# A change to a kernel

A Trainium2 kernel in raw Bass. Each change is traced through the code before it is run; then its result is given, and at the end why.

## The inputs

From the reference program:

~~~python
kernel_name = 'mk_adaln_d1_jaxref_r4_91c680'
~~~

The reference program's inputs, by name, type and shape:

~~~text
L0_attn_x: float32 [16, 512, 256]
L0_attn_Wq: float32 [512, 256]
L0_attn_Wkv_down: float32 [64, 256]
L0_attn_Wk_up: float32 [512, 64]
L0_attn_Wv_up: float32 [512, 64]
L0_attn_Wo: float32 [256, 512]
L0_ffn_Wr: float32 [256, 8]
L0_ffn_br: float32 [8]
L0_ffn_W1: float32 [8, 256, 1024]
L0_ffn_b1: float32 [8, 1024]
L0_ffn_W2: float32 [8, 1024, 256]
L0_ffn_b2: float32 [8, 256]
L0_ffn_gamma: float32 [256]
L0_ffn_beta: float32 [256]
L0_ffn_token_mask: int32 [4, 512]
L0_c: float32 [16, 256]
L0_wmod: float32 [256, 1536]
~~~

## The kernel

This version passes the check below. Parts that the changes do not touch are left out, as marked.

~~~python
import math
from contextlib import ExitStack
import concourse.bass as bass
from concourse import mybir
F32, F32R = mybir.dt.float32, mybir.dt.float32r
U32, I32 = mybir.dt.uint32, mybir.dt.int32
ALU, ACT, AX = mybir.AluOpType, mybir.ActivationFunctionType, mybir.AxisListType
P = 128
NB, T, D = 16, 512, 256
H, R = 8, 64
KC = D // P
TC = T // P
NT = NB * T
NCH = NT // P
E, F = 8, 1024
CAP = -(-NT * 5 // (E * 4))
BLK = 256
# ... lines 18 to 20 left out
class Stream:
    def __init__(self, sem, per, step, base):
        self.sem, self.per, self.step, self.base = sem, per, step, base
    def done(self, ins):
        ins.then_inc(self.sem, self.step)
    def wait(self, eng, b, k):
        value = b * (self.per * self.step) + (k + 1) * self.step + self.base
        if not isinstance(value, int) or value > self.base:
            eng.wait_ge(self.sem, value)
# ... lines 30 to 37 left out
        self.sem, self.parity = sem, parity
    def done(self, ins):
        ins.then_inc(self.sem, 16)
    def wait(self, eng, b):
        eng.wait_ge(self.sem, b * 8 + (16 - 8 * self.parity))
class Chain:
    def __init__(self, eng, sem):
        self.eng, self.sem, self.n = eng, sem, 0
# ... lines 46 to 49 left out
def hi_lo_matmul(eng, out, lhs, rhs, first=True, last=True):
    eng.matmul(out, lhs[0], rhs[0], start=first, stop=False)
    eng.matmul(out, lhs[0], rhs[1], start=False, stop=False)
    return eng.matmul(out, lhs[1], rhs[0], start=False, stop=last)
def build_program(nc, ap, out):
    top = ExitStack()
    with top:
        def sb(name, shape, dt=F32, ctx=top):
            return ctx.enter_context(nc.sbuf_tensor(name, shape, dt))
        def sem(name, ctx=top):
            return ctx.enter_context(nc.semaphore(name))
        PS = top.enter_context(nc.psum_tensor("PS", [P, 8, 512], F32))
        h2_dram = nc.dram_tensor("h2_rows", [NT + SPARES, D + E], F32).ap()
        acc_dram = nc.dram_tensor("acc_rows", [NT + SPARES, D], F32).ap()
        mod_dram = nc.dram_tensor("mod_rows", [NB, 5, D], F32).ap()
        m = dict(PS=PS, h2_dram=h2_dram, acc_dram=acc_dram, mod_dram=mod_dram)
        m["X1"] = sb("X1", [P, NCH, D])
        m["IDENT"] = sb("IDENT", [P, P])
        m["LOGITS"] = sb("LOGITS", [P, NCH, E])
        m["SAME"] = sb("SAME", [P, P])
        with ExitStack() as attn:
            def sba(name, shape, dt=F32):
                return sb(name, shape, dt, attn)
            for k, shape, dt in (
# ... lines 74 to 76 left out
                    ("EPSC", [P, 2 * TC], F32), ("HALF", [P, 2 * TC], F32), ("ONE5", [P, 2 * TC], F32), ("NEG1", [P, 2 * TC], F32),
                    ("WR", [P, KC, E], F32), ("BR", [P, E], F32),
                    ("SA", [P, KC, NB], F32), ("CA1", [P, KC, NB], F32),
                    ("K2", [P, 2, T], F32R), ("Q2", [P, H, T], F32R),
                    ("V1", [P, 2, TC, R], F32), ("ONE", [P, R], F32)):
# ... lines 82 to 99 stand in the diff
    PS, IDENT, X1, LOGITS = m["PS"], m["IDENT"], m["X1"], m["LOGITS"]
    AH, AL, DH, DL, GH, GL, WR, BR = (m[k] for k in ("AH", "AL", "DH", "DL", "GH", "GL", "WR", "BR"))
    x_rows = ap["L0_attn_x"].rearrange("b (c p) n -> p (b c) n", p=P)
    NHI, NLO = sb("NHI", [P, KC, T], F32R), sb("NLO", [P, KC, T], F32R)
    MODB = sb("MODB", [P, 4, D])
    K1, K2 = sb("K1", [P, 2, T], F32R), m["K2"]
    V1, ONE = m["V1"], m["ONE"]
    Q1, Q2 = sb("Q1", [P, H, T], F32R), m["Q2"]
    NMAX, MROW = sb("NMAX", [P, 2, 2 * TC]), sb("MROW", [2 * TC, P], F32R)
    PF, SF = sb("PF", [P, 2 * TC, T]), sb("SF", [P, 2, 2, T])
    SPAN = (NB - 4) * TC * D
    def late(offset, *shape, rows=P):
        size = math.prod(shape)
        assert offset + size <= SPAN
        flat = X1[0:rows, 4 * TC:NCH, :].rearrange("p c n -> p (c n)")[:, offset:offset + size]
        if len(shape) == 2:
            return flat.rearrange("p (j n) -> p j n", j=shape[0])
        return flat
    WQ, WK, WD = late(0, H, D, rows=R), late(2048, H, R, rows=R), late(2560, D, rows=R)
    C, SG, ST = late(2816, D, rows=NB), late(3072, D, rows=NB), late(3328, KC, NB)
    DIFF, DIFM = late(3360, P).bitcast(I32), late(3488, P).bitcast(I32)
    WM, WO, WV = late(3616, KC, 6 * D), late(6688, KC, H * R), late(7712, H // 2, R)
    WOT, GB, MR = late(8224, H // 2, D), late(9248, 2, D, rows=NB), late(9760, 5, D, rows=NB)
    MA = late(11040, 2, D, rows=NB)
    ZERO = MODB[:, :, :].rearrange("p j n -> p (j n)")[:, 0:D + E]
    silu_ps = PS[:, 0, 0:KC * NB].rearrange("p (k b) -> p k b", k=KC)
    modt_ps = PS[:, 1, 0:4 * NB].rearrange("p (j b) -> p j b", j=4)
# ... lines 127 to 135 left out
    XF, RDEN = sb("XF", [P, T]), sb("RDEN", [P, T // 32])
    XH, XL = sb("XH", [P, H // 2, T], F32R), sb("XL", [P, H // 2, T], F32R)
    XN1, H2 = sb("XN1", [P, TC, D]), sb("H2", [P, TC, D])
    LTF = sb("LTF", [P, T])
    YT = sb("YT", [P, 2, D])
    NF, H2T = sb("NF", [P, KC, T]), sb("H2T", [P, TC, KC, P])
# ... lines 142 to 146 left out
    def S(name, per, step=1, base=1):
        streams.append(Stream(sem(name), per, step, base))
        return streams[-1]
    s_st, s_mx = S("st", UNITS), S("mx", UNITS)
    s_pv, s_den, s_sum = S("pv", TC * (H // 2)), S("den", H // 2), S("sum", (TC - 1) * H)
    s_mt, s_q, s_proj, s_n1t, s_lat, s_vt, s_h2t, s_lg = (
        S("mt", H // 2), S("q", 4), S("proj", TC), S("n1t", KC), S("lat", 1), S("vt", 1), S("h2t", TC), S("lg", 1))
    s_exp, s_qhi, s_latc, s_v, s_nf = S("exp", UNITS), S("qhi", 16), S("latc", 3), S("vv", 1), S("nf", KC)
    s_xn1, s_xn2, s_h2c, s_xhi, s_mrow = S("xn1", TC), S("xn2", TC), S("h2c", TC), S("xhi", H // 2), S("mrow", H // 2)
    s_mred, s_x, s_qlo, s_nhi, s_klo = S("mred", UNITS), S("x", 4 * (H // 2)), S("qlo", 8), S("nhi", KC), S("klo", 1)
    s_y, s_x1, s_lgc = S("y", TC), S("x1", TC), S("lgc", 1)
    s_xlo = S("xlo", H // 2)
    NORM_OPS = 9
    s_stat = [S("stat1", 2 * TC), S("stat2", 2 * TC)]
    s_norm = S("norm", NORM_OPS)
    s_hmul, s_hadd, s_gbb, s_nlo = S("hmul", TC), S("hadd", TC), S("gbb", TC), S("nlo", KC)
    s_xin = m["s_xin"]
    s_modin = [PairStream(sem(f"modin{j}"), j) for j in range(2)]
    s_mdma, m["s_h2out"] = S("mdma", H // 2, 16), S("h2out", 2, 16)
# ... lines 166 to 197 left out
    FREED = {"mrow": (s_mrow, 1, 0), "proj": (s_y, 1, 0), "q": (s_qlo, 2, 1), "n1t": (s_nf, 1, 0), "lat": (s_klo, 1, 0),
# ... lines 199 to 202 left out
    def exists(b):
        return not isinstance(b, int) or 0 <= b < NB
    def job_bank(job):
        return PS[:, 6 + banks[job], :]
    def final(b):
        return isinstance(b, int) and b == NB - 1
# ... lines 209 to 212 left out
    def wait_job_bank(eng, b, job):
        at = ORDER.index(job) - 1
        while True:
# ... lines 216 to 219 left out
            if banks[kind, idx, off] == banks[job] and exists(bb):
                stream, each, last = FREED[kind]
                stream.wait(eng, bb, idx * each + last)
# ... lines 223 to 226 left out
    def batches(eng, body, first=3, looped=NB - 6):
        only = bass.OrderedEngineSet([eng.engine])
        for b in range(-2, first):
            body(b, b % 2)
        with nc.Fori(0, looped // 2, engines=only, hint_back_edge=True) as i:
            for j in range(2):
                body(i * 2 + (first + j), (first + j) % 2)
        for b in range(first + looped, NB + 2):
            body(b, b % 2)
    with nc.Block() as block:
        @block.sync
        def _(sp):
# ... lines 239 to 252 left out
            for j, name in enumerate(("L0_ffn_gamma", "L0_ffn_beta")):
                sp.dma_start(GB[:, j, :], ap[name].partition_broadcast(NB)).then_inc(s_gb, 16)
# ... lines 255 to 287 left out
        @block.gpsimd
        def _(pool):
            pool.memset(IDENT[:, :], 0.0).then_inc(s_id, 1)
            pool.wait_ge(s_id, 1)
            pool.affine_select(out=IDENT[:, :], in_=IDENT[:, :], compare_op=ALU.not_equal, fill=1.0, base=0,
# ... lines 293 to 302 left out
            def norm_scale(b):
# ... lines 304 to 306 left out
                cols, k, st = slice(0 if new else TC, 2 * TC if old else TC), scale_of(b), s_norm
                mean, var = MV[:, cols, 0], MV[:, cols, 1]
                v, y, t, nmr = (x[:, cols] for x in (NV, NY, NTMP, NB1))
                eps, half, one5, neg1 = (x[:, cols] for x in (EPSC, HALF, ONE5, NEG1))
# ... lines 311 to 347 left out
            def body(b, par):
                for n in range(UNITS):
# ... lines 350 to 358 left out
                    for job in [x for x in ORDER if x[0] == "n1t" and (at_slot(x) + LAG["n1t"]) % UNITS == n]:
                        idx, jb = job[1], b + job[2]
                        if exists(jb):
                            s_nhi.wait(pool, jb, idx)
                            s_q.wait(pool, jb - 1, 3)
                            s_nlo.done(pool.tensor_tensor(NLO[:, idx, :], NF[:, idx, :], NHI[:, idx, :].bitcast(F32),
                                                          ALU.subtract))
                    if n % 8 == (XH_AT + 1) % 8:
                        xb, p = unit(b, n - XH_AT - 1)
                        p = p // 8
                        if exists(xb) and not (final(xb) and p == H // 2 - 1):
                            s_xhi.wait(pool, xb, p)
                            s_proj.wait(pool, xb - 1, TC - 1)
                            s_xlo.done(pool.tensor_tensor(XL[:, p, :], XF[:, :], XH[:, p, :].bitcast(F32), ALU.subtract))
# ... lines 373 to 386 left out
            s_xn2.wait(pool, NB - 1, TC - 1)
            for c in range(TC):
                add_beta(NB - 1, c)
        @block.scalar
        def _(act):
# ... lines 392 to 394 left out
            for j in range(2):
                act.activation(DH[:, :, j * R:(j + 1) * R], wdt_ps, ACT.Copy).then_inc(s_aset, 1)
            act.activation(C[:, 0:1], C[:, 1:2], ACT.Exp)
            def body(b, par):
                for n in range(UNITS):
                    at = (b, n) if isinstance(b, int) else None
                    if at == (-1, 8):
                        act.wait_ge(s_pset, A_DONE)
                        for k in range(KC):
                            act.activation(AH[:, k, :], PS[:, 4 + k, :], ACT.Copy, scale=float(R) ** -0.5).then_inc(s_aset, 1)
                        act.wait_ge(s_dset, SA_DONE)
                    if at == (-1, 12):
                        act.wait_ge(s_pset, WOT_T)
                        for j in range(2):
                            act.activation(WOT[:, 2 * j:2 * j + 2, :], PS[:, 3 * j, :].rearrange("p (j n) -> p j n", j=2),
                                           ACT.Copy).then_inc(s_aset, 1)
                    if at == (-1, 13):
                        act.wait_ge(s_pset, G_DONE)
                        for j in range(2):
                            act.activation(GH[:, 2 * j:2 * j + 2, :], PS[:, 3 * j, :].rearrange("p (j n) -> p j n", j=2),
                                           ACT.Copy).then_inc(s_aset, 1)
                    if at == (-1, 26):
                        act.wait_ge(s_pset, MODS)
                        for j, raw in ((0, PS[0:NB, 1, 0:D]), (2, PS[0:NB, 1, D:2 * D]), (1, PS[0:NB, 0, 0:D]), (4, PS[0:NB, 0, D:2 * D])):
                            act.activation(MR[:, j, :], raw, ACT.Copy).then_inc(s_aset, 1)
# ... lines 420 to 424 left out
                    for job, odds in [(job, odds) for job in ORDER for odds, lag in ACTS.get(job[0], ()) if (at_slot(job) + lag) % UNITS == n]:
# ... lines 426 to 432 left out
                        if kind == "mrow":
                            s_mt.wait(act, jb, idx)
                            s_mdma.wait(act, jb, idx - 1)
                            s_mrow.done(act.activation(MROW[:, :], bank[0:2 * TC, 0:P], ACT.Copy))
                        elif kind == "q":
                            s_q.wait(act, jb, idx)
                            s_st.wait(act, jb - 1, 8 * idx + 7)
                            for odd in odds:
                                for half in range(2):
                                    s_qhi.done(act.activation(Q1[half * R:(half + 1) * R, 2 * idx + odd, :],
                                                              bank[odd * R:(odd + 1) * R, :], ACT.Copy))
                        elif kind == "lat":
                            s_lat.wait(act, jb, 0)
                            s_st.wait(act, jb - 2, UNITS - 1)
                            s_latc.done(act.activation(K1[0:R, jp, :], bank[0:R, :], ACT.Copy))
                            s_vt.wait(act, jb - 1, 0)
                            s_latc.done(act.activation(LTF[:, :], bank, ACT.Copy))
                            s_latc.wait(act, jb, 0)
                            s_latc.done(act.activation(K2[0:R, jp, :], K1[0:R, jp, :].bitcast(F32), ACT.Copy))
                        elif kind == "vt":
                            s_vt.wait(act, jb, 0)
                            s_pv.wait(act, jb - 2, TC * (H // 2) - 1)
                            s_v.done(act.activation(V1[:, jp, :, :],
                                                      bank.rearrange("p (c r) -> p c r", c=TC)[:, :, 0:R], ACT.Copy))
# ... lines 457 to 461 left out
                        elif kind == "h2t":
                            s_h2t.wait(act, jb, idx)
                            s_lg.wait(act, jb - 1, 0)
                            s_h2c.done(act.activation(H2T[:, idx, :, :], bank[:, 0:D].rearrange("p (k n) -> p k n", k=KC),
                                                      ACT.Copy))
                    for _, pb in due((OUT_AT,), b, n):
                        row = snap(act, pb * T)
# ... lines 469 to 471 left out
                        for dram in (m["h2_dram"], m["acc_dram"]):
                            rows = dram[bass.ds(row, T), 0:D].rearrange("(c p) n -> p c n", p=P)
# ... lines 474 to 485 left out
                    if n % 8 == XH_AT % 8:
                        xb, p = unit(b, n - XH_AT)
                        p = p // 8
                        if exists(xb):
                            s_x.wait(act, xb, 4 * p + 3)
                            s_proj.wait(act, xb - 1, TC - 1)
                            s_xhi.done(act.activation(XH[:, p, :], XF[:, :], ACT.Copy))
            batches(act, body)
        @block.vector
        def _(dve):
# ... lines 496 to 508 left out
            def normalise(b, n, place):
# ... lines 510 to 522 left out
                elif (part, place) == (1, 1):
                    s_x.wait(dve, xb, 4 * p + 1)
                    s_x.done(dve.transpose(XF[:, :], RDEN[:, :].unsqueeze(2).broadcast_to([P, T // 32, 32])))
# ... lines 526 to 529 left out
            def finish(b, n):
                p = H // 2 - 1
                if n + UNITS == XH_AT + 8 * p + 1:
                    s_xhi.wait(dve, b, p)
                    s_proj.wait(dve, b - 1, TC - 1)
                    s_xlo.done(dve.tensor_tensor(XL[:, p, :], XF[:, :], XH[:, p, :].bitcast(F32), ALU.subtract))
# ... lines 536 to 546 left out
            def low_keys():
                dve.wait_ge(s_aset, DH_DONE)
                for j in range(2):
                    chain(dve.tensor_tensor(DL[:, :, j * R:(j + 1) * R], wdt_ps, DH[:, :, j * R:(j + 1) * R].bitcast(F32), ALU.subtract))
            def low_queries():
                dve.wait_ge(s_aset, AH_DONE)
                for k in range(KC):
                    chain(dve.scalar_tensor_tensor(out=AL[:, k, :], in0=PS[:, 4 + k, :], scalar=float(R) ** -0.5,
                                                   in1=AH[:, k, :].bitcast(F32), op0=ALU.mult, op1=ALU.subtract))
            def low_outputs():
                dve.wait_ge(s_aset, GH_DONE)
                for j in range(2):
                    chain(dve.tensor_tensor(GL[:, 2 * j:2 * j + 2, :], PS[:, 3 * j, :].rearrange("p (j n) -> p j n", j=2),
                                            GH[:, 2 * j:2 * j + 2, :].bitcast(F32), ALU.subtract))
# ... lines 561 to 575 left out
            def body(b, par):
                pb, pp, nb = b - 1, 1 - par, b + 2
                for n in range(UNITS):
# ... lines 579 to 609 left out
                    for job in [x for x in ORDER if (at_slot(x) + LAG[x[0]]) % UNITS == n]:
# ... lines 611 to 616 left out
                        if kind == "q":
                            for odd in range(2):
                                s_qhi.wait(dve, jb, 4 * idx + 2 * odd + 1)
                                h = 2 * idx + odd
                                s_qlo.done(dve.tensor_tensor(Q2[0:R, h, :], bank[odd * R:(odd + 1) * R, :],
                                                             Q1[odd * R:(odd + 1) * R, h, :].bitcast(F32), ALU.subtract))
# ... lines 623 to 636 left out
                        elif kind == "lat":
                            s_latc.wait(dve, jb, 1)
                            s_klo.done(dve.tensor_tensor(K1[R:P, jp, :], bank[R:P, :], K1[0:R, jp, :].bitcast(F32), ALU.subtract))
# ... lines 640 to 657 left out
        @block.tensor
        def _(pe):
            def project(b, job, pairs):
                rows = slice(job[1] * P, (job[1] + 1) * P)
# ... lines 662 to 667 left out
            for k in range(KC):
                last = pe.transpose(silu_ps[:, k, :], SG[:, k * P:(k + 1) * P], IDENT[0:NB, 0:NB])
# ... lines 670 to 677 left out
            for k in range(KC):
                last = pe.transpose(wdt_ps[:, k, :], WD[:, k * P:(k + 1) * P], IDENT[0:R, 0:R])
# ... lines 680 to 684 left out
            def modulation(j):
                for k in range(KC):
                    last = pe.matmul(PS[0:NB, 1 - j, :], ST[:, k, :], WM[:, k, 2 * (j + 1) * D:2 * (j + 2) * D],
                                     start=(k == 0), stop=(k == KC - 1))
                return last
            def output_rows():
                pe.wait_ge(s_wo, 32)
                pe.wait_ge(s_dset, SA_DONE)
                for j in range(H // 2):
                    for k in range(KC):
                        last = pe.transpose(pair_ps(j)[:, k * P:(k + 1) * P], WO[:, k, j * P:(j + 1) * P], IDENT[:, :])
                last.then_inc(s_pset, 1)
            def value_outputs():
                pe.wait_ge(s_aset, WOT_DONE)
                for j in range(H // 2):
                    for odd in range(2):
                        rows = slice(odd * R, (odd + 1) * R)
                        last = pe.matmul(pair_ps(j)[rows, :], WV[rows, j, :], WOT[rows, j, :], start=True, stop=True)
                last.then_inc(s_pset, 1)
            def body(b, par):
                for n in range(UNITS):
# ... lines 706 to 733 left out
                    if exists(tb):
# ... lines 735 to 741 left out
                        keys = slice(c * P, (c + 1) * P)
# ... lines 743 to 752 left out
                    for job in JOBS.get(n, []):
# ... lines 754 to 760 left out
                        if kind == "mrow":
                            s_mred.wait(pe, jb, 8 * idx + 7)
                            s_mt.done(pe.transpose(bank[0:2 * TC, 0:P], NMAX[:, idx % 2, :], IDENT[:, :]))
                        elif kind == "q":
                            s_nhi.wait(pe, jb, KC - 1)
                            s_nlo.wait(pe, jb, KC - 1)
                            cols = slice(2 * idx * R, 2 * (idx + 1) * R)
                            for k in range(KC):
                                last = hi_lo_matmul(pe, bank, (AH[:, k, cols], AL[:, k, cols]),
# ... lines 770 to 778 left out
                        elif kind == "vt":
                            s_latc.wait(pe, jb, 2)
                            for c in range(TC):
                                last = pe.transpose(bank[:, c * P:(c + 1) * P], LTF[:, c * P:(c + 1) * P], IDENT[:, :])
                            s_vt.done(last)
                        elif kind == "n1t":
                            s_xn1.wait(pe, jb, TC - 1)
                            for c in range(TC):
                                last = pe.transpose(bank[:, c * P:(c + 1) * P], XN1[:, c, idx * P:(idx + 1) * P], IDENT[:, :])
# ... lines 788 to 792 left out
                        elif kind == "h2t":
# ... lines 794 to 797 left out
                            for k in range(KC):
                                last = pe.transpose(bank[:, k * P:(k + 1) * P], H2[:, idx, k * P:(k + 1) * P], IDENT[:, :])
# ... lines 800 to 845 left out
def route(nc, ap, m, sem, sb, block):
    PS, IDENT, LOGITS = m["PS"], m["IDENT"], m["LOGITS"]
    NS = NCH // TC
    BIG = 127 * P
    SLOTC = E * CAP // P
    NDIG, HALF_BITS, BASE, BY_DVE = 10, 15, 8, 4
    RING = 8
    STEPS = 2 * NCH // RING
    EQ, OH1, OH2, L2 = (sb(x, [P, NCH, E]) for x in ("EQ", "OH1", "OH2", "L2"))
    KEY = sb("KEY", [P, TC, NS, E])
# ... lines 856 to 862 stand in the diff
    CAND, CNTS, NEXTC = sb("CAND", [P, 2, BASE]), sb("CNTS", [P, BASE - 1]), sb("NEXTC", [P, BASE])
    PASS, DIG = sb("PASS", [P, BASE - 1]), sb("DIG", [P, 1])
    def weight(d):
        return float(BASE ** (NDIG // 2 - 1 - d % (NDIG // 2)) << (HALF_BITS if d < NDIG // 2 else 0))
    CNT = sb("CNT", [P, 8])
    ECOLI, ECOL = sb("ECOLI", [P, 1], I32), sb("ECOL", [P, 1])
    D1, D12 = sb("D1", [P, NCH]), sb("D12", [P, 2, NCH])
# ... lines 870 to 875 stand in the diff
    SPARE, LF, LM = sb("SPARE", [P, SLOTC]), sb("LF", [P, SLOTC]), sb("LM", [P, SLOTC])
    ZTOK = sb("ZTOK", [P, 2 * NCH])
    MID, AT_MID = NT // 2, 3.0 * NT / 4
    NBR, NBD = sb("NBR", [1, 6, E]), sb("NBD", [P, E])
    PICK, PICKS, TABLE = sb("PICK", [1, E, E]), sb("PICKS", [1, 3, E, E]), sb("TABLE", [1, 3 * E + 2])
# ... lines 881 to 888 left out
    cnt_ps, off_ps, tot_ps = PS[:, 1, 0:BASE - 1], PS[:, 2, 0:1], PS[:, 3, 0:1]
# ... lines 890 to 893 left out
    @block.gpsimd
    def _(pool):
# ... lines 896 to 913 left out
        link(pool.iota(COUNT[:, :], pattern=[[1, BASE]], base=0, channel_multiplier=0, allow_small_or_imprecise_dtypes=True))
# ... lines 915 to 918 left out
        link(pool.memset(NEED[:, 0:BY_DVE], float(CAP)))
        link(pool.memset(NEED[:, BY_DVE:], float(2 * CAP - NT)))
# ... lines 921 to 923 left out
        for half in range(2):
            rows = slice(NDIG // 2 * half, NDIG // 2 * (half + 1))
            link(pool.tensor_tensor(LEVEL[:, rows, :], LEVEL[:, rows, :],
                                    MID2[:, half:half + 1, :].broadcast_to([P, NDIG // 2, BASE]), ALU.add))
        link(pool.tensor_scalar(MOVE[:, :, :], LEVEL[:, :, :], -1.0, None, ALU.mult))
        for half in range(2):
            first, last = NDIG // 2 * half, NDIG // 2 * (half + 1) - 1
            link(pool.tensor_tensor(MOVE[:, first:last, :], MOVE[:, first:last, :], LEVEL[:, first + 1:last + 1, :], ALU.add))
# ... lines 932 to 945 left out
    @block.scalar
    def _(act):
        act.wait_ge(s_dd, 1)
        act.activation(EX[:, :], DEN[:, :], ACT.Exp).then_inc(s_exp, 1)
        for d in range(NDIG):
# ... lines 951 to 953 left out
            for j in range(BY_DVE + 1, BASE):
                act.activation(JUNK[j - 1][:, :], (LOW if d >= NDIG // 2 else HI)[:, :], ACT.Sign, bias=CAND[:, d % 2, j:j + 1],
                               accum_out=CNTS[:, j - 1:j]).then_inc(s_cnta, 1)
        tok = TOK1[:, :, :].rearrange("p j n -> p (j n)")
        with act.Fori(0, STEPS // 2) as i:
            for par in range(2):
                j = i * 2 + par
                act.wait_ge(s_oe, j + 1)
                for r in range(RPOOL, RING):
# ... lines 963 to 968 stand in the diff
        sp.dma_start(m["B2"][:, :, :], ap["L0_ffn_b2"].partition_broadcast(P)).then_inc(m["s_b"], 16)
        sp.dma_start(m["GBG"][:, :, :], m["mod_dram"][:, 4, :].partition_broadcast(P)).then_inc(m["s_gbg"], 16)
        sp.wait_ge(s_key, TC)
        rows = m["h2_dram"][0:NT, D:D + E].rearrange("(c q p) e -> q p c e", p=P, q=TC)
# ... lines 973 to 975 left out
        e = sp.value_load(m["INFO"][0:1, 0:1], min_val=0, max_val=E - 1)
        w1, w2 = weight_rows(ap)
        k_row, f_row = sp.snap(e * KC), sp.snap(e * (F // P))
        m["s_w1"].done(sp.dma_start(m["W1F"][:, :, :], w1[:, bass.ds(k_row, KC), :]))
        m["s_w2"].done(sp.dma_start(m["W2F"][:, :, :], w2[:, bass.ds(f_row, F // P), :]))
        sp.wait_ge(s_tab, 16 * TC)
    @block.tensor
    def _(pe):
        pe.wait_ge(s_key, TC)
        for q in range(TC):
            last = pe.transpose(kt_ps[:, q * P:(q + 1) * P], KEY[:, q, :, :].rearrange("p c e -> p (c e)"), IDENT[:, :])
        last.then_inc(s_kt, 1)
        for d in range(NDIG):
            pe.wait_ge(s_cnt, BY_DVE * (d + 1))
            pe.wait_ge(s_cnta, (BASE - 1 - BY_DVE) * (d + 1))
# ... lines 991 to 998 left out
        for q in range(TC):
            last = pe.transpose(dt_ps[:, q * P:(q + 1) * P], DST[:, q * P:(q + 1) * P], IDENT[:, :])
# ... lines 1001 to 1014 left out
    @block.vector
    def _(dve):
# ... lines 1017 to 1031 left out
        link(dve.tensor_tensor(DEN[:, :], M2[:, :], M1[:, :], ALU.subtract))
# ... lines 1033 to 1050 left out
        m["s_h2out"].wait(dve, NB - 1, 1)
        keys = kt_ps.bitcast(U32)
        link(dve.tensor_scalar(BITS[:, 0, :], keys, HALF_BITS, HALF_BITS, ALU.logical_shift_right, ALU.logical_shift_left))
        dve.tensor_copy(HI[:, :], BITS[:, 0, :].bitcast(I32)).then_inc(s_split, 1)
# ... lines 1055 to 1057 left out
        def digit(d):
            half, par, last = d // (NDIG // 2), d % 2, d % (NDIG // 2) == NDIG // 2 - 1
            dve.wait_ge(s_db, d + 1)
            for j in range(1, BY_DVE + 1):
                dve.tensor_scalar(JUNK[j - 1][:, :], (HI, LOW)[half][:, :], CAND[:, par, j:j + 1], None, ALU.is_ge, ALU.add,
                                  accum_out=CNTS[:, j - 1:j]).then_inc(s_cnt, 1)
            dve.tensor_tensor(NEXTC[:, :], CAND[:, par, :], MOVE[:, d, :], ALU.add).then_inc(s_ab, 1)
            if d == 0:
                link(dve.tensor_scalar(BITS[:, 1, :], keys, (1 << HALF_BITS) - 1, None, ALU.bitwise_and))
            if d == 1:
                dve.tensor_copy(LO[:, :], BITS[:, 1, :]).then_inc(s_split, 1)
# ... lines 1069 to 1081 left out
        dve.scalar_tensor_tensor(out=LOW[:, :], in0=HI[:, :], scalar=CAND[:, NDIG // 2 % 2, 0:1], in1=LO[:, :], op0=ALU.subtract,
# ... lines 1083 to 1094 left out
        link(dve.tensor_scalar(ECOL[:, :], ECOLI[:, :], float(CAP), float(-1 - BIG), ALU.mult, ALU.add))
        dve.wait_ge(s_sum, NDIG + 1)
        link(dve.tensor_scalar(CNT[:, 4:5], tot_ps, -1.0, float(CAP), ALU.mult, ALU.add))
        link(dve.tensor_tensor(CNT[:, 4:5], CNT[:, 4:5], off_ps, ALU.subtract))
# ... lines 1099 to 1109 left out
        for j in range(1, -(-CAP // BLK)):
            link(dve.scalar_tensor_tensor(out=CNT[:, 6:7], in0=tot_ps, scalar=float(j * BLK), in1=CNT[:, 6:7],
                                          op0=ALU.is_gt, op1=ALU.add))
        link(dve.tensor_scalar(NBD[:, :], IDENT[:, 0:E], CNT[:, 6:7], None, ALU.mult))
# ... lines 1114 to 1124 left out
        link(dve.tensor_tensor(cum, cum, nb, ALU.subtract))
        link(dve.tensor_tensor(cua, cua, act_, ALU.subtract))
# ... lines 1127 to 1134 left out
        link(dve.tensor_copy(m["INFO"][:, :], TABLE[:, :]))
# ... lines 1136 to 1149 left out
        with dve.Fori(0, STEPS // 2) as i:
            for par in range(2):
                j = i * 2 + par
                dve.wait_ge(s_mm, j + 1)
                dve.tensor_tensor(OE[:, par, :, :], IOT[:, 0:SLOTC].unsqueeze(1).broadcast_to([P, RING, SLOTC]),
                                  AF[:, bass.ds(j * RING, RING)].unsqueeze(2).broadcast_to([P, RING, SLOTC]),
                                  ALU.is_equal).then_inc(s_oe, 1)
# ... lines 1157 to 1162 stand in the diff
        link(dve.tensor_tensor(LF[:, :], LF[:, :], LM[:, :], ALU.add))
        dve.scalar_tensor_tensor(out=m["IDX"][:, :], in0=list_ps, scalar=float(MID - 1), in1=LF[:, :], op0=ALU.add,
                                 op1=ALU.add).then_inc(m["s_idx"], 1)
def expert_tiles(m, sem, sb):
    streams = []
    def S(name, per, step=1, base=1):
        streams.append(Stream(sem(name), per, step, base))
# ... lines 1170 to 1177 stand in the diff
    x["y"], x["gcopy"] = S("fy", BT, 1, 2 * BT + 1), S("fgcopy", 1)
    m["xs"], m["xstreams"], m["s_init"], m["s_idx"] = x, streams, sem("finit"), sem("fidx")
    for k in ("TOKN", "TOKG", "TOKP", "TOKS"):
# ... lines 1181 to 1187 stand in the diff
        m["xs"]["sc"].done(pool.indirect_dma_start(out=m["acc_dram"], out_offset=off, in_=m["YS"][:, t, :], in_offset=None,
                                                   compute_op=ALU.add))
def first_scatter(pool, m):
    start(pool, m["xstreams"])
    s_init = m["s_init"]
    for k in ("TOKP", "TOKG", "TOKS", "TOKN"):
        pool.iota(m[k][:, :].bitcast(I32), pattern=[[P, BLK // P]], base=NT, channel_multiplier=1).then_inc(s_init, 1)
    pool.memset(m["YS"][:, :, :], 0.0).then_inc(s_init, 1)
    pool.memset(m["GATEp"][:, :], 0.0).then_inc(s_init, 1)
    pool.memset(m["NOUGHT"][:, :], 0).then_inc(s_init, 1)
    pool.wait_ge(s_init, 7)
    scatter(pool, m)
def experts(nc, ap, m, sem, sb, block):
    PS, IDENT, IDX, INFO = m["PS"], m["IDENT"], m["IDX"], m["INFO"]
    FC, BT = F // P, BLK // P
    MAXB, LEAD = CAP // BLK, 3
# ... lines 1204 to 1211 stand in the diff
    XTH, XTL = sb("XTH", [P, KC, BLK], F32R), sb("XTL", [P, KC, BLK], F32R)
    HF, HH, HL = sb("HF", [P, 4, BLK]), sb("HH", [P, 4, BLK], F32R), sb("HL", [P, 4, BLK], F32R)
    YB, GATES, NEXT = sb("YB", [P, BT, D]), sb("GATES", [P, BT]), sb("NEXT", [P, BT])
    HELD = sb("HELD", [P, 1])
    s_w1, s_w2, s_b = m["s_w1"], m["s_w2"], m["s_b"]
    s_w1h, s_w2h, s_w1l, s_w2l, s_gx, s_sc, s_tok = (m["xs"][x] for x in ("w1h", "w2h", "w1l", "w2l", "gx", "sc", "tok"))
    s_t, s_m1, s_m2, s_gate, s_yb, s_xh, s_xl = (m["xs"][x] for x in ("t", "m1", "m2", "gate", "yb", "xh", "xl"))
    s_gelu, s_hh, s_hl, s_y, s_gcopy = (m["xs"][x] for x in ("gelu", "hh", "hl", "y", "gcopy"))
# ... lines 1220 to 1226 left out
    def actives(eng):
        return eng.value_load(INFO[0:1, 3 * E:3 * E + 1], min_val=1, max_val=E)
    def each(eng, first, middle, last):
        with eng.Fori(0, actives(eng)) as a:
            e = eng.value_load(INFO[0:1, bass.ds(a, 1)], min_val=0, max_val=E - 1)
            more = eng.value_load(INFO[0:1, bass.ds(a + E, 1)], min_val=1, max_val=MAXB - 1)
            g0 = eng.value_load(INFO[0:1, bass.ds(a + 2 * E, 1)], min_val=0, max_val=E * MAXB)
            if first is not None:
                first(e, a, g0)
            with eng.Fori(0, more) as k:
                middle(e, a, g0 + k, k)
            last(e, a, g0 + more, more)
    @block.sync
# ... lines 1240 to 1249 stand in the diff
    @block.gpsimd
    def _(pool):
        def gate(j):
            return pool.tensor_tensor(GATE[:, j:j + 1], GATE[:, GATES_USED:], GATE[:, GATES_USED:], ALU.add)
        def shift(g):
            s_sc.wait(pool, g, BT - 1)
# ... lines 1256 to 1261 left out
        def block(e, a, g, k):
            s_t.wait(pool, g, -1)
            s_gate.wait(pool, g, -1)
            s_tok.wait(pool, g, -1)
            gate(0)
            s_tok.done(pool.tensor_copy(TOKN[:, :], IDX[:, bass.ds(e * (CAP // P) + k * BT, BT)]))
            s_tok.wait(pool, g, 0)
            gate(1)
            for t in range(BT):
                off = bass.IndirectOffsetOnAxis(ap=TOKN[:, t:t + 1], axis=0)
                pool.indirect_dma_start(out=XG[:, t, :], out_offset=None, in_=m["h2_dram"], in_offset=off).then_inc(s_gx.sem, 16)
            shift(g)
            s_y.wait(pool, g, -BT - 1)
            gate(4)
# ... lines 1276 to 1283 stand in the diff
            s_tok.wait(pool, g, -1)
            s_tok.done(gate(5))
            s_tok.wait(pool, g, 0)
            shift(g)
            s_y.wait(pool, g, -BT - 1)
            gate(3)
# ... lines 1290 to 1303 stand in the diff
                s_m1.wait(act, g, f)
                s_hl.wait(act, g, f - 4)
                s_gelu.done(act.activation(HF[:, f % 4, :], h_bank(f), ACT.Gelu, bias=B1[:, bass.ds(e * FC + f, 1)]))
# ... lines 1307 to 1317 stand in the diff
            s_t.wait(dve, g, 0)
            s_m1.wait(dve, g, -1)
            for c in range(KC):
                s_xh.done(dve.tensor_copy(XTH[:, c, :], xt[:, c, :]))
                s_xh.wait(dve, g, c)
                s_xl.done(dve.tensor_tensor(XTL[:, c, :], xt[:, c, :], XTH[:, c, :].bitcast(F32), ALU.subtract))
        def next_gates(e, g):
            s_gx.wait(dve, g, 0)
            s_gcopy.wait(dve, g, -1)
# ... lines 1327 to 1336 stand in the diff
            for f in range(FC):
                s_gelu.wait(dve, g, f)
                s_m2.wait(dve, g, f - 4)
                s_hh.done(dve.tensor_copy(HH[:, f % 4, :], HF[:, f % 4, :]))
                s_hh.wait(dve, g, f)
                s_hl.done(dve.tensor_tensor(HL[:, f % 4, :], HF[:, f % 4, :], HH[:, f % 4, :].bitcast(F32), ALU.subtract))
                if f == 2:
                    s_gate.wait(dve, g, 0)
                    s_y.wait(dve, g, -1)
                    s_gcopy.done(dve.tensor_copy(GATES[:, :], NEXT[:, :]))
                    b2 = B2[:, bass.ds(e, 1), :].rearrange("p a n -> p (a n)")
                    s_gcopy.wait(dve, g, 0)
                    for t in range(BT):
                        s_yb.done(dve.tensor_scalar(YB[:, t, :], b2, GATES[:, t:t + 1], None, ALU.mult))
                if f == 5 and more:
# ... lines 1352 to 1357 stand in the diff
            for t in range(BT):
                s_y.done(dve.scalar_tensor_tensor(out=YS[:, t, :], in0=y_bank(t), scalar=GATES[:, t:t + 1], in1=YB[:, t, :],
                                                  op0=ALU.mult, op1=ALU.add))
        dve.wait_ge(s_b, 32)
        each(dve, expert, lambda e, a, g, k: block(e, a, g, True), lambda e, a, g, k: block(e, a, g, False))
    @block.tensor
    def _(pe):
        def transposes(g):
            s_gx.wait(pe, g, 0)
            s_xl.wait(pe, g, -1)
            for c in range(KC):
                for t in range(BT):
                    last = pe.transpose(xt_bank[:, c * BLK + t * P:c * BLK + (t + 1) * P], XG[:, t, c * P:(c + 1) * P], IDENT[:, :])
            s_t.done(last)
        def mm1(g, f):
            s_gelu.wait(pe, g, f - 4)
            cols = slice(f * P, (f + 1) * P)
            for c in range(KC):
                if f == 0:
                    s_xl.wait(pe, g, c)
                last = hi_lo_matmul(pe, h_bank(f), (W1H[:, c, cols], W1L[:, c, cols]),
                                    (XTH[:, c, :], XTL[:, c, :]), c == 0, c == KC - 1)
            s_m1.done(last)
        def mm2(a, g, f):
# ... lines 1382 to 1385 left out
            for t in range(BT):
                rows = slice(t * P, (t + 1) * P)
                last = hi_lo_matmul(pe, y_bank(t), (HH[:, f % 4, rows], HL[:, f % 4, rows]),
                                    (W2H[:, f, :], W2L[:, f, :]), f == 0, f == FC - 1)
            s_m2.done(last)
        def expert(e, a, g):
            transposes(g)
            s_w1l.wait(pe, a, 0)
            for f in range(LEAD):
# ... lines 1395 to 1400 stand in the diff
                mm2(a, g, f - LEAD)
            for f in range(FC - LEAD, FC):
                mm2(a, g, f)
            if more:
                for f in range(LEAD):
                    mm1(g + 1, f)
        pe.wait_ge(s_b, 32)
        pe.transpose(xt_bank[:, 0:E * FC], B1R[:, :], IDENT[0:E * FC, 0:E * FC]).then_inc(s_b1t, 1)
        pe.wait_ge(s_b1, 1)
        each(pe, expert, lambda e, a, g, k: block(e, a, g, True), lambda e, a, g, k: block(e, a, g, False))
def last_norm(nc, out, m, sem, sb, block):
    X1, PS, GBG, s_gbg = m["X1"], m["PS"], m["GBG"], m["s_gbg"]
    GROUPS = (2, 4, 4, 4, 2)
    FIRST = [sum(GROUPS[:j]) * TC for j in range(len(GROUPS) + 1)]
    STEPS, VAR_DONE, PAIRS, BANKS = 10, 6, NCH // 2, 8
    A = sb("A", [P, NCH, D])
    S6 = sb("S6", [P, NCH, 6])
    VAR, DEL, SUM, Y, TMP, NMR = (sb(x, [P, NCH]) for x in ("VAR", "DELt", "SUMt", "Yr", "TMP", "NMR"))
    GATE, HALF = sb("GATEt", [P, NB]), sb("HALFt", [P, NCH])
    s_half = sem("thalf")
    s_in, s_first = [sem(f"tin{b}") for b in range(NB)], [sem(f"tfirst{c}") for c in range(TC)]
    s_pow, s_gate, s_stat, s_step, s_xn, s_mul, s_add, s_out = (sem(x) for x in ("tpow", "tgate", "tstat", "tstep", "txn", "tmul", "tadd", "tout"))
    acc_rows = m["acc_dram"][0:NT, :].rearrange("(c p) n -> p c n", p=P)
    out_rows = out.rearrange("b (c p) n -> p (b c) n", p=P)
    def batch(tile, b):
        return tile[:, b * TC:(b + 1) * TC, :]
    def pair_bank(q):
        return PS[:, q % BANKS, :]
# ... lines 1429 to 1434 stand in the diff
        for b in range(1, NB):
            sp.dma_start(batch(A, b), batch(acc_rows, b)).then_inc(s_in[b], 16)
        for b in range(NB):
            sp.wait_ge(s_add, 2 * b + 2)
            sp.dma_start(batch(out_rows, b), batch(X1, b)).then_inc(s_out, 16)
        sp.wait_ge(s_out, 16 * NB)
    @block.vector
    def _(dve):
# ... lines 1443 to 1450 left out
        def step(j, k):
            cols = slice(FIRST[j], FIRST[j + 1])
            v, d, t, y, s, nmr = (x[:, cols] for x in (VAR, DEL, TMP, Y, SUM, NMR))
            mean_e, m2_e, mean_o, m2_o = (S6[:, cols, i] for i in (1, 2, 4, 5))
# ... lines 1455 to 1457 left out
            elif k == 1:
                dve.tensor_tensor(d, mean_e, mean_o, ALU.subtract).then_inc(s_step, 1)
# ... lines 1460 to 1482 left out
        def scale(q):
            dve.wait_ge(s_xn, 2 * q + 2)
            dve.tensor_tensor(A[:, 2 * q:2 * q + 2, :], pair_bank(q).rearrange("p (c n) -> p c n", c=2),
                              GBG[:, 2 * q // TC:2 * q // TC + 1, :].broadcast_to([P, 2, D]), ALU.mult).then_inc(s_mul, 1)
        dve.wait_ge(s_gbg, 16)
# ... lines 1488 to 1508 left out
    @block.scalar
# ... lines 1510 to 1517 left out
    @block.gpsimd
    def _(pool):
        pool.memset(HALF[:, :], -0.5).then_inc(s_half, 1)
        pool.wait_ge(s_half, 1)
        def power(j):
            cols = slice(FIRST[j], FIRST[j + 1])
            pool.wait_ge(s_step, STEPS * j + VAR_DONE)
            pool.tensor_tensor(Y[:, cols], VAR[:, cols], HALF[:, cols], ALU.pow).then_inc(s_pow, 1)
# ... lines 1526 to 1533 left out
def kernel(**inputs):
# ... lines 1535 to 1539 left out
    for name, value in inputs.items():
        arrays[f"in_{name}"] = np.ascontiguousarray(value)
        aps[name] = nc.dram_tensor(f"in_{name}", arrays[f"in_{name}"].shape, mybir.dt.from_np(arrays[f"in_{name}"].dtype),
                                   kind="ExternalInput").ap()
    out = nc.dram_tensor("out_x", (NB, T, D), F32, kind="ExternalOutput").ap()
    build_program(nc, aps, out)
    return run(nc, [arrays], core_ids=[0]).results[0]["out_x"]
~~~

## The check

Each version is built for the chip and then run in the instruction-level simulator with its race detector on. The run must end, and the outputs must be finite and agree with the reference within bounds. A version can fail by a data race, a semaphore race, a deadlock, NaN or inf, wrong values, a read of memory that it has not written, or a refusal by the build. The simulator fills memory that was never written with NaN and refuses most reads of bytes that still belong to an earlier tile.

## Change 1, to the kernel above

~~~diff
--- before.py
+++ after.py
@@ -82,18 +82,21 @@
                 m[k] = sba(k, shape, dt)
             m["s_xin"] = [PairStream(sem(f"xin{j}"), j) for j in range(2)]
             attention(nc, ap, m, sem, sba)
-        m["IDX"] = sb("IDX", [P, E * CAP // P], U32)
-        m["INFO"] = sb("INFO", [1, 3 * E + 2], I32)
-        m["W1F"], m["W2F"] = sb("W1F", [P, KC, F]), sb("W2F", [P, F // P, D])
-        m["B1R"], m["B2"] = sb("B1R", [E * F // P, P]), sb("B2", [P, E, D])
         m["GBG"], m["s_gbg"] = sb("GBG", [P, NB, D]), sem("tgbg")
+        m["INFO"], m["GATEp"] = sb("INFO", [1, 3 * E + 2], I32), sb("GATEp", [P, 7])
         m["s_w1"], m["s_w2"], m["s_b"] = Stream(sem("fw1"), 1, 16, 0), Stream(sem("fw2"), 1, 16, 0), sem("fb")
-        expert_tiles(m, sem, sb)
         with nc.Block() as block:
-            with ExitStack() as tiles:
-                route(nc, ap, m, sem, lambda name, shape, dt=F32: sb(name, shape, dt, tiles), block)
-            with ExitStack() as tiles:
-                experts(nc, ap, m, sem, lambda name, shape, dt=F32: sb(name, shape, dt, tiles), block)
+            with ExitStack() as kept:
+                def sbk(name, shape, dt=F32):
+                    return sb(name, shape, dt, kept)
+                m["IDX"] = sbk("IDX", [P, E * CAP // P], U32)
+                m["W1F"], m["W2F"] = sbk("W1F", [P, KC, F]), sbk("W2F", [P, F // P, D])
+                m["B1R"], m["B2"] = sbk("B1R", [E * F // P, P]), sbk("B2", [P, E, D])
+                expert_tiles(m, sem, sbk)
+                with ExitStack() as tiles:
+                    route(nc, ap, m, sem, lambda name, shape, dt=F32: sb(name, shape, dt, tiles), block)
+                with ExitStack() as tiles:
+                    experts(nc, ap, m, sem, lambda name, shape, dt=F32: sb(name, shape, dt, tiles), block)
             with ExitStack() as tiles:
                 last_norm(nc, out, m, sem, lambda name, shape, dt=F32: sb(name, shape, dt, tiles), block)
 def attention(nc, ap, m, sem, sb):
@@ -856,7 +859,6 @@
     M1, M2, I1, I2, EX, W1, W2, DEN = (sb(x, [P, NCH]) for x in ("M1", "M2", "I1", "I2", "EX", "W1", "W2", "DENr"))
     RANK8 = sb("RANK8", [P, E])
     HI, LO, LOW, GT, EQT, SEL, SCAN, DST, ZT = (sb(x, [P, T]) for x in ("HI", "LO", "LOW", "GT", "EQT", "SEL", "SCAN", "DST", "ZT"))
-    BITS, JUNK = sb("BITS", [P, 2, T], U32), [sb(f"JUNK{j}", [P, T]) for j in range(BASE - 1)]
     SAME, LOWER, ONES, DIFF = m["SAME"], sb("LOWER", [P, P]), sb("ONES", [P, P]), sb("DIFFr", [P, P], I32)
     LEVEL, STEP, MOVE = (sb(x, [P, NDIG, BASE]) for x in ("LEVEL", "STEP", "MOVE"))
     SIGN, COUNT, MID2, NEED = sb("SIGN", [P, BASE]), sb("COUNT", [P, BASE]), sb("MID2", [P, 2, BASE]), sb("NEED", [P, BASE - 1])
@@ -870,6 +872,9 @@
     DI, AI, BI = (sb(x, [P, 2 * NCH], U32) for x in ("DI", "AI", "BI"))
     AF, BF = sb("AF", [P, 2 * NCH]), sb("BF", [P, 2 * NCH])
     TOK1, IOT = sb("TOK1", [P, 2, NCH]), sb("IOT", [P, P])
+    with ExitStack() as digits:
+        BITS = digits.enter_context(nc.sbuf_tensor("BITS", [P, 2, T], U32))
+        JUNK = [digits.enter_context(nc.sbuf_tensor(f"JUNK{j}", [P, T], F32)) for j in range(BASE - 1)]
     OB, OE, OA = sb("OB", [P, 2, RING, P], F32R), sb("OE", [P, 2, RING, SLOTC]), sb("OA", [P, 2, RING, SLOTC], F32R)
     RPOOL = 5
     ZP = sb("ZP", [P, P])
@@ -963,6 +968,8 @@
                     act.activation(OA[:, par, r, :], OE[:, par, r, :], ACT.Copy,
                                    scale=tok[:, bass.ds(j * RING + r, 1)]).then_inc(s_oact, 1)
         m["s_h2out"].wait(act, NB - 1, 1)
+        high_weights_1(act, m, 0)
+        high_weights_2(act, m, 0)
     @block.sync
     def _(sp):
         sp.dma_start(m["B1R"][:, :], ap["L0_ffn_b1"].rearrange("e (f p) -> (e f) p", p=P)).then_inc(m["s_b"], 16)
@@ -1157,6 +1164,7 @@
                 dve.tensor_tensor(OB[:, par, :, :], IOT[:, :].unsqueeze(1).broadcast_to([P, RING, P]),
                                   BF[:, bass.ds(j * RING, RING)].unsqueeze(2).broadcast_to([P, RING, P]),
                                   ALU.is_equal).then_inc(s_ob, 1)
+        low_weights_1(dve, m, 0, 0)
         dve.wait_ge(s_list, 1)
         link(dve.scalar_tensor_tensor(out=LF[:, :], in0=list_ps, scalar=0.0, in1=SPARE[:, :], op0=ALU.is_equal, op1=ALU.mult))
         link(dve.tensor_scalar(LM[:, :], list_ps, AT_MID, -AT_MID, ALU.is_equal, ALU.mult))
@@ -1170,8 +1178,10 @@
         return streams[-1]
     FC, BT = F // P, BLK // P
     x = {}
-    for k in ("w1h", "w2h", "w1l", "w2l"):
-        x[k] = S("f" + k, 1)
+    for k, per in (("w1h", 2), ("w2h", 1), ("w1l", 2), ("w2l", 1)):
+        x[k] = S("f" + k, per)
+    for k, shape in (("W1H", [P, KC, F]), ("W1L", [P, KC, F]), ("W2H", [P, FC, D]), ("W2L", [P, FC, D])):
+        m[k] = sb(k, shape, F32R)
     x["gx"], x["sc"], x["tok"] = S("fgx", 1, 16 * BT, 0), S("fsc", BT, 16, 0), S("ftok", 4)
     x["t"], x["m1"], x["m2"], x["gate"], x["yb"] = S("ft", 1), S("fm1", FC), S("fm2", FC, 1, 4), S("fgate", 1), S("fyb", BT)
     x["xh"], x["xl"], x["gelu"], x["hh"], x["hl"] = S("fxh", KC), S("fxl", KC), S("fgelu", FC, 1, 4), S("fhh", FC), S("fhl", FC, 1, 4)
@@ -1181,7 +1191,21 @@
         m[k] = sb(k, [P, BT], U32)
     m["DUMMY"] = sb("DUMMY", [P, 2])
     m["NOUGHT"] = sb("NOUGHT", [P, BT], U32)
-    m["YS"], m["GATEp"] = sb("YS", [P, BT, D]), sb("GATEp", [P, 7])
+    m["YS"] = sb("YS", [P, BT, D])
+def half_of_inner(j):
+    return slice(j * (F // 2), (j + 1) * (F // 2))
+def high_weights_1(act, m, a):
+    m["s_w1"].wait(act, a, 0)
+    for j in range(2):
+        cols = half_of_inner(j)
+        m["xs"]["w1h"].done(act.activation(m["W1H"][:, :, cols], m["W1F"][:, :, cols], ACT.Copy))
+def high_weights_2(act, m, a):
+    m["s_w2"].wait(act, a, 0)
+    m["xs"]["w2h"].done(act.activation(m["W2H"][:, :, :], m["W2F"][:, :, :], ACT.Copy))
+def low_weights_1(dve, m, a, j):
+    cols = half_of_inner(j)
+    m["xs"]["w1h"].wait(dve, a, j)
+    m["xs"]["w1l"].done(dve.tensor_tensor(m["W1L"][:, :, cols], m["W1F"][:, :, cols], m["W1H"][:, :, cols].bitcast(F32), ALU.subtract))
 def scatter(pool, m):
     for t in range(BLK // P):
         off = bass.IndirectOffsetOnAxis(ap=m["TOKS"][:, t:t + 1], axis=0)
@@ -1204,8 +1228,7 @@
     GATES_USED = 6
     assert CAP % BLK == 0
     W1F, W2F, B1R, B2 = (m[x] for x in ("W1F", "W2F", "B1R", "B2"))
-    W1H, W1L = sb("W1H", [P, KC, F], F32R), sb("W1L", [P, KC, F], F32R)
-    W2H, W2L = sb("W2H", [P, FC, D], F32R), sb("W2L", [P, FC, D], F32R)
+    W1H, W1L, W2H, W2L = (m[x] for x in ("W1H", "W1L", "W2H", "W2L"))
     B1, DUMMY = sb("B1", [P, E * FC]), m["DUMMY"]
     XG = sb("XG", [P, BT, D + E])
     TOKN, TOKG, TOKP, TOKS, NOUGHT, YS, GATE = (m[x] for x in ("TOKN", "TOKG", "TOKP", "TOKS", "NOUGHT", "YS", "GATEp"))
@@ -1240,10 +1263,11 @@
     def _(sp):
         w1, w2 = weight_rows(ap)
         nact = actives(sp)
+        sp.wait_ge(s_gx.sem, 16 * BT)
         with sp.Fori(0, nact) as a:
             e = sp.value_load(INFO[0:1, bass.ds(a + 1, 1)], min_val=0, max_val=E - 1)
             k_row, f_row = sp.snap(e * KC), sp.snap(e * FC)
-            s_w1l.wait(sp, a, 0)
+            s_w1l.wait(sp, a, 1)
             s_w1.done(sp.dma_start(W1F[:, :, :], w1[:, bass.ds(k_row, KC), :]))
             s_w2l.wait(sp, a, 0)
             s_w2.done(sp.dma_start(W2F[:, :, :], w2[:, bass.ds(f_row, FC), :]))
@@ -1276,8 +1300,9 @@
             scatter(pool, m)
         pool.wait_ge(m["s_tab"], 16 * TC)
         m["s_h2out"].wait(pool, NB - 1, 1)
-        pool.wait_ge(m["s_idx"], 1)
-        each(pool, None, block, block)
+        def first(e, a, g):
+            pool.wait_ge(m["s_idx"], 1)
+        each(pool, first, block, block)
         total = pool.value_load(INFO[0:1, 3 * E + 1:3 * E + 2], min_val=2, max_val=E * MAXB)
         for late in range(2):
             g = total + late
@@ -1290,14 +1315,6 @@
             scatter(pool, m)
     @block.scalar
     def _(act):
-        def expert(e, a, g):
-            act.activation(DUMMY[:, 0:1], IDENT[:, 0:1], ACT.Copy)
-            s_w1.wait(act, a, 0)
-            s_m1.wait(act, g, -1)
-            s_w1h.done(act.activation(W1H[:, :, :], W1F[:, :, :], ACT.Copy))
-            s_w2.wait(act, a, 0)
-            s_m2.wait(act, g, -1)
-            s_w2h.done(act.activation(W2H[:, :, :], W2F[:, :, :], ACT.Copy))
         def block(e, a, g, k):
             act.activation(DUMMY[:, 1:2], IDENT[:, 0:1], ACT.Gelu)
             for f in range(FC):
@@ -1307,11 +1324,13 @@
         act.wait_ge(s_b1t, 1)
         act.activation(B1[:, :], xt_bank[:, 0:E * FC], ACT.Copy).then_inc(s_b1, 1)
         act.wait_ge(s_b1, 1)
-        each(act, expert, block, block)
-        nact = actives(act)
-        s_w1.wait(act, nact, 0)
-        s_w2.wait(act, nact, 0)
-        act.activation(DUMMY[:, 0:1], IDENT[:, 0:1], ACT.Copy)
+        def last(e, a, g, k):
+            block(e, a, g, k)
+            high_weights_1(act, m, a + 1)
+            s_m2.wait(act, g, FC - 1)
+            act.activation(DUMMY[:, 0:1], IDENT[:, 0:1], ACT.Copy)
+            high_weights_2(act, m, a + 1)
+        each(act, None, block, last)
     @block.vector
     def _(dve):
         def split_tokens(g):
@@ -1327,10 +1346,9 @@
             dve.memset(HELD[:, :], 0.0)
             s_gate.done(dve.tensor_copy(NEXT[:, :].unsqueeze(2), XG[:, :, bass.ds(e + D, 1)]))
         def expert(e, a, g):
-            s_w1h.wait(dve, a, 0)
-            s_w1l.done(dve.tensor_tensor(W1L[:, :, :], W1F[:, :, :], W1H[:, :, :].bitcast(F32), ALU.subtract))
             next_gates(e, g)
             split_tokens(g)
+            low_weights_1(dve, m, a, 1)
             s_w2h.wait(dve, a, 0)
             s_w2l.done(dve.tensor_tensor(W2L[:, :, :], W2F[:, :, :], W2H[:, :, :].bitcast(F32), ALU.subtract))
         def block(e, a, g, more):
@@ -1352,6 +1370,8 @@
                     next_gates(e, g + 1)
             if more:
                 split_tokens(g + 1)
+            else:
+                low_weights_1(dve, m, a + 1, 0)
             s_sc.wait(dve, g + 2, BT - 1)
             s_m2.wait(dve, g, FC - 1)
             s_yb.wait(dve, g, BT - 1)
@@ -1395,6 +1415,8 @@
                 mm1(g, f)
         def block(e, a, g, more):
             for f in range(LEAD, FC):
+                if f == FC // 2:
+                    s_w1l.wait(pe, a, 1)
                 mm1(g, f)
                 if f == 4 and more:
                     transposes(g + 1)
@@ -1429,6 +1451,8 @@
     @block.sync
     def _(sp):
         total = sp.value_load(m["INFO"][0:1, 3 * E + 1:3 * E + 2], min_val=2, max_val=E * CAP // BLK)
+        nact = sp.value_load(m["INFO"][0:1, 3 * E:3 * E + 1], min_val=1, max_val=E)
+        m["xs"]["w2h"].wait(sp, nact, 0)
         m["xs"]["sc"].wait(sp, total + 2, BLK // P - 1)
         for c in range(TC):
             sp.dma_start(A[:, c:c + 1, :], acc_rows[:, c:c + 1, :]).then_inc(s_first[c], 16)
~~~

### Trace

1. Hunks in order.
- build_program: GBG, INFO and GATEp go to the outer stack. IDX, W1F, W2F, B1R, B2 and the `expert_tiles` tiles go into `kept`, which closes before `last_norm`.
- route: BITS and JUNK go into a closed inner stack `digits`; OB, OE, OA follow at its address.
- route scalar: splits of weight 0, W1H in two halves, then W2H. Route vector: W1L half 0.
- expert_tiles: w1h and w1l get `per` 2; W1H, W1L, W2H, W2L join `kept`; helpers are added.
- experts sync: waits on `s_gx.sem` at 32 and on `s_w1l` (a,1). Gpsimd: the `s_idx` wait moves into `first`. Scalar: splits for a+1 move into `last`. Vector: W1L half 1 in `expert`, half 0 of a+1 in the last block. PE: `s_w1l` (a,1) at f = 4.
- last_norm sync: waits on w2h (nact,0).

2. Sizes. CAP = 1280, SLOTC = 80. BITS 4096 + JUNK 7·2048 = 18432 B. OB 8192 + OE 5120 + OA 5120 = 18432 B. OB covers BITS and JUNK[0..1]; OE covers JUNK[2], JUNK[3] and half of JUNK[4]; OA covers the rest.

3. Can a JUNK write land after an OB, OE or OA write? Scalar writes JUNK[4..6] with `s_cnta`, vector JUNK[0..3] with `s_cnt`. PE waits for both each digit, and vector waits `s_sum` at NDIG + 1 before its OE loop. Scalar and pool write OA only from OE, after `s_oe`. BITS row 1 was read at d = 1, with `s_split`. All of this precedes the loop.

4. Space in bytes per partition. Outer: X1 65536, IDENT 512, LOGITS 2048, SAME 512, GBG 16384, INFO 104, GATEp 28 = 85124. Kept: IDX 320, W1F and W2F 16384, B1R 512, B2 8192, split weights 32768, small tiles 56, YS 2048 = 60280. The route starts at about 145404. Its printed tiles sum to about 59.7 KB, ending near 205.1 KB of about 212.8 KB. Roughly 7.7 KB remains, and lines 881 to 888 are left out. No overflow shows.

5. The block waits on `s_h2out` after attention, so DMAs from H2 can outlive it. Which route tiles lie over H2? The attention sizes put H2 at about 190848 to 194944. Route tiles up to IOT take 37952 B, so BITS/JUNK spans about 183356 to 201788. Vector writes BITS after `m["s_h2out"].wait(dve, NB - 1, 1)`, and scalar's JUNK needs digits that vector made later. ZP starts above H2. The pool's early iotas do not lie over H2. B1R, B2 and GBG lie below 111 KB. YS lies near 143.3 to 145.4 KB, over Q1, MROW or PF, whose DMA consumers are in the attention loop.

6. Weight 0. Sync loads W1F and W2F in the route. Scalar waits `s_w1` ≥ 16 and writes W1H half 0, then half 1. Vector's `low_weights_1(dve, m, 0, 0)` waits w1h ≥ 2 with base 1. Is the base increment ordered? `start` in `first_scatter` gives it; its call site is left out. A call before the pool's OA loop would be ordered before scalar's late `s_oe` values. No printed line shows otherwise. F32R outputs are bitcast on reading, as elsewhere.

7. Counts for expert a. w1h waits are 2a+2 and 2a+3; w1l the same. Scalar gives two per expert, vector one in the route or last block and one in `expert`. For a = 0: half 0 from the route, half 1 from `expert`. For nact: half 0 only, and nobody waits for its half 1. Sync waits w1l at 2a+3 for a up to nact−1, value 2·nact+1, which is produced.

8. Was a guard lost with the removed `s_m1.wait(act, g, -1)`? `last` runs `block` first, whose eighth GELU waited `s_m1` (g,7), so all W1H reads by PE are done. Vector's read of W1H half 1 ended before `s_w1l` (a,1), which sync awaited before the load that `s_w1` reports. W2H has `s_m2.wait(act, g, FC - 1)`, and vector's W2H read ended at w2l before the reload.

9. W1L half 0 of a+1 is written after vector waited `s_gelu` (g,7), thus after mm1 f = 7. Half 1 follows in the next `expert`. PE reads columns 0–511 for f = 0..3 and waits w1l (a,1) at f = 4, column 512. The halves agree.

10. A cycle? In the last block vector needs w1h (a+1,0); scalar needs its GELUs, gated by HH and HL that vector has already made, and the load of a+1, which needs w1l (a,1), made in `expert`. The y outputs come after that, and scalar's W2 split waits only `s_m2`. In `expert`, vector waits `s_t`; PE does the transposes before waiting w1l. Sync's new wait at 32 = 16·BT needs only the first gather, whose inputs rest on weight 0 at most. The second gather lies behind `s_t`, so the value is unambiguous.

11. Pool now reads INFO before `s_idx`. Does anything order that read? INFO is written by `link(dve.tensor_copy(m["INFO"]...` before vector's OE loop, and scalar takes only r from RPOOL = 5 up, so the pool handles r = 0..4 from OE, behind `s_oe`; its lines are left out. IDX itself is still read after `first`.

12. last_norm: A spans about 85124 to 150660, over the whole `kept` set and early expert tiles. Scalar's final accesses end at w2h (nact), awaited by sync, and scalar by then had awaited both final loads, so no weight DMA is in flight. DUMMY is written earlier on scalar, a strict FIFO. YS and TOKS are read by scatters covered by sc (total+2). GATEp lies outside.

13. Vector's W1L write for nact has no direct wait by sync. It is issued before the last y operations, whose `s_y` leads through pool and scatter to sc. The Trainium skill's TensorE page describes a strict FIFO queue, and its VectorE page says that held operations start after earlier ones; the VectorE page warns about reading a just-written result, and no such read occurs here. The y operations also wait `s_sc` and `s_m2`. This is the thinnest order, though a long split precedes later work and a whole DMA chain follows.

14. HALF of last_norm, near 153.8 KB, lies over HF. Pool's memset follows its last scatters, hence `s_y`, after every HF read.

15. No certain fault emerges. The riskiest new access is A's DMA over W1F, W1L and W2H, closed by `m["xs"]["w2h"].wait(sp, nact, 0)` together with the `sc` wait. What remains is the unseen start of the streams and vector's FIFO order. The forecast is a pass.

Verdict before the run: it passes the check (chance of passing: 77 in 100).

### Result

The version passed the check. It also gave the right result on a Trainium2 chip.

## Why change 1 passed

A near version failed with a data race:

~~~text
RaceCondition: Single-core race (core 0)
WRITE(A) without proper synchronization with prior op READ(GATEp) which is Pool instruction #1041, but this WRITE is only synchronized with Pool instructions through #1040. The current op is SDMA packets on HWDGE queue of SP (qSPDynamicHW) engines 0,1,2,3,4,5,6,7,8,9,10,11,12,13,14,15 (#143 on engine 0).
Prior Instruction I-11389 :  PL TensorTensor wait:S[fy]>=R[Pool_tmp_11386] out=[dt.float32@GATEp_set+3:[[7, 128], [1, 1]]] in=[dt.float32@GATEp_set+6:[[7, 128], [1, 1]], dt.float32@GATEp_set+6:[[7, 128], [1, 1]]] op=AluOpType.add 
[cut]
~~~

From that version to this one:

~~~diff
--- before.py
+++ after.py
@@ -84,5 +84,5 @@
             attention(nc, ap, m, sem, sba)
         m["GBG"], m["s_gbg"] = sb("GBG", [P, NB, D]), sem("tgbg")
-        m["INFO"] = sb("INFO", [1, 3 * E + 2], I32)
+        m["INFO"], m["GATEp"] = sb("INFO", [1, 3 * E + 2], I32), sb("GATEp", [P, 7])
         m["s_w1"], m["s_w2"], m["s_b"] = Stream(sem("fw1"), 1, 16, 0), Stream(sem("fw2"), 1, 16, 0), sem("fb")
         with nc.Block() as block:
@@ -1192,5 +1192,5 @@
     m["DUMMY"] = sb("DUMMY", [P, 2])
     m["NOUGHT"] = sb("NOUGHT", [P, BT], U32)
-    m["YS"], m["GATEp"] = sb("YS", [P, BT, D]), sb("GATEp", [P, 7])
+    m["YS"] = sb("YS", [P, BT, D])
 def half_of_inner(j):
     return slice(j * (F // 2), (j + 1) * (F // 2))
~~~

In the near version `GATEp` came from `expert_tiles(m, sem, sbk)`, so its bytes went back when `kept` closed and last_norm's `A` took the region. The message names the pair: an SP-queue DMA writes `A`, and a Pool TensorTensor reads `GATEp_set+6` and writes `+3` after a wait on `fy`. That is `gate(3)` in the pool's tail, after `s_y.wait(pool, g, -BT - 1)`. It carries no `done`. Sync's write is ordered with Pool only through #1040, and this is #1041. The `sc` wait in last_norm reports the scatter DMAs; by the message, it does not cover that Pool read.

This version allocates `sb("GATEp", [P, 7])` on the outer stack. `A` then starts at about 85124, just above `GATEp`'s 28 bytes, and ends at about 150660, so the unsignalled read has nothing to collide with. Before change 1 `GATEp` also stood in the outer allocations. The rule drawn from the message: an SBUF tile laid over another needs a wait, an explicit drain or a barrier that covers the last compute instructions that read and wrote the old one.

Two printed waits serve tiles still under `A`: `m["xs"]["w2h"].wait(sp, nact, 0)` for scalar's last split, and `sc` at `total + 2` for the scatters that read `YS`. Vector's last `W1L` write has no direct wait, only the indirect order of step 13.

The trace in hindsight. The forecast was right. Step 12 decided it with "GATEp lies outside", but never said that `gate(3)` lacks an increment, and step 15 ranked the weight tiles as riskiest.

Step 4 is false in "small tiles 56": four TOK tiles, `DUMMY` and `NOUGHT` at 8 bytes each give 48, so kept is 60272 and the sizes ahead of the route sum to 145396. The BITS/JUNK span in step 5, by sizes alone, becomes 183348 to 201780.

Step 10 is false in "waits only `s_m2`": `high_weights_2` also waits `s_w2`.

Steps 4, 5, 6 and 11 rest partly on left-out lines, and step 13 on inference about queue order. The pass settles space, stream start, INFO and the last `W1L` write for the simulator; the chip run gave right results but proves no ordering.

To carry over. When tiles move into a scope that closes before a later phase reuses the bytes, list each tile's last reader and last writer, including dummy instructions without an increment, and check that the new writer's waits or a barrier cover them. A DMA's completion did not cover such a Pool read here.
